# Limiting the outstanding indirect DMAs on the GpSimd queue in the expert scatter and gather loops

A Trainium2 kernel in raw Bass, reviewed for correctness before it was run.

## The reference

~~~python
import numpy as np
import jax
import jax.numpy as jnp
def _softmax(x, axis=-1):
    return jax.nn.softmax(x, axis=axis)
def _gelu(x):
    return jax.nn.gelu(x, approximate=True)
def _silu(x):
    return jax.nn.silu(x)
def _sigmoid(x):
    return jax.nn.sigmoid(x)
def _layernorm(x, axis=-1, eps=1e-05):
    m = jnp.mean(x, axis=axis, keepdims=True)
    v = jnp.var(x, axis=axis, keepdims=True)
    return (x - m) / jnp.sqrt(v + eps)
def _scatter_add(tgt, idx, src, axis=0):
    return tgt.at[idx].add(src)
def _segment_sum(src, seg, n):
    return jax.ops.segment_sum(src, seg, n)
kernel_name = 'mk_early_fusion_embed_d1_tok_img768_r4_cdc8c9'
def setup_inputs(seed: int=0):
    np.random.seed(seed)
    _w = jnp.asarray
    def _rec_inputs():
        import jax
        import jax.numpy as jnp
        _rk = jax.random.key(seed)
        x = -0.000348323 + 0.999952 * jax.random.normal(jax.random.fold_in(_rk, 1), (64, 3, 96, 96), jnp.float32)
        x_txt = jax.random.randint(jax.random.fold_in(_rk, 51), (64, 32), 0, 12564, jnp.int32)
        return (x, x_txt)
    x, x_txt = _rec_inputs()
    def _L0_tok_setup():
        import jax, jax.numpy as jnp
        import numpy as np
        PATCH = 16
        EMBED = 192
        IMG = 96
        CH = 3
        NP_ = (IMG // PATCH) ** 2
        key = jax.random.key(seed)
        k1, k2, k3 = jax.random.split(key, 3)
        x = jax.random.normal(k1, (32, CH, IMG, IMG), dtype=jnp.float32)
        in_feat = PATCH * PATCH * CH
        lim = 1.0 / np.sqrt(in_feat)
        W = jax.random.uniform(k2, (EMBED, in_feat), dtype=jnp.float32, minval=-lim, maxval=lim)
        b = jax.random.uniform(k3, (EMBED,), dtype=jnp.float32, minval=-lim, maxval=lim)
        pos = jnp.zeros((1, NP_, EMBED), dtype=jnp.float32)
        return {'x': x, 'W': W, 'b': b, 'pos': pos}
    _L0_tok_all = _L0_tok_setup()
    _L0_tok_in = {k: v for k, v in _L0_tok_all.items() if k in ('W', 'b', 'pos')}
    del _L0_tok_all
    def _L0_txt_setup():
        import jax, jax.numpy as jnp
        import numpy as np
        VOCAB = 50257
        FRONT = 768
        EMBED = 192
        key = jax.random.key(seed)
        k1, k2, k3, k4, k5, k6 = jax.random.split(key, 6)
        idxs = jax.random.randint(k1, (4, 1024), 0, VOCAB, dtype=jnp.int64 if jax.config.jax_enable_x64 else jnp.int32)
        tok_embed = jax.random.normal(k2, (VOCAB, FRONT), dtype=jnp.float32)
        lim1 = 1.0 / np.sqrt(FRONT)
        W1 = jax.random.uniform(k3, (EMBED, FRONT), minval=-lim1, maxval=lim1, dtype=jnp.float32)
        b1 = jax.random.uniform(k4, (EMBED,), minval=-lim1, maxval=lim1, dtype=jnp.float32)
        lim2 = 1.0 / np.sqrt(EMBED)
        W2 = jax.random.uniform(k5, (EMBED, EMBED), minval=-lim2, maxval=lim2, dtype=jnp.float32)
        b2 = jax.random.uniform(k6, (EMBED,), minval=-lim2, maxval=lim2, dtype=jnp.float32)
        return {'idxs': idxs, 'tok_embed': tok_embed, 'W1': W1, 'b1': b1, 'W2': W2, 'b2': b2}
    _L0_txt_all = _L0_txt_setup()
    _L0_txt_in = {k: v for k, v in _L0_txt_all.items() if k in ('tok_embed', 'W1', 'b1', 'W2', 'b2')}
    del _L0_txt_all
    def _L0_attn_setup():
        import jax, jax.numpy as jnp
        import numpy as np
        NUM_HEADS = 12
        BITS_W = 8
        BITS_A = 8
        BITS_S = 4
        EPS = 1.1920928955078125e-07
        def fq_weight(w):
            qmin, qmax = (-2 ** (BITS_W - 1), 2 ** (BITS_W - 1) - 1)
            mn = jnp.minimum(w.min(axis=1, keepdims=True), 0.0)
            mx = jnp.maximum(w.max(axis=1, keepdims=True), 0.0)
            scale = jnp.maximum((mx - mn) / float(qmax - qmin), EPS)
            zp = qmin - jnp.round(mn / scale)
            wq = jnp.clip(jnp.round(w / scale) + zp, qmin, qmax)
            return (wq - zp) * scale
        def fq_act(x):
            qmin, qmax = (-2 ** (BITS_A - 1), 2 ** (BITS_A - 1) - 1)
            mn = jnp.minimum(x.min(), 0.0)
            mx = jnp.maximum(x.max(), 0.0)
            scale = jnp.maximum((mx - mn) / float(qmax - qmin), EPS)
            zp = qmin - jnp.round(mn / scale)
            xq = jnp.clip(jnp.round(x / scale) + zp, qmin, qmax)
            return ((xq - zp) * scale, scale)
        def int_log_softmax(x, scale):
            x_int = x / scale
            x_int = x_int - x_int.max(axis=-1, keepdims=True)
            x0, n = (-0.6931, 30)
            x0_int = jnp.floor(x0 / scale)
            x_int = jnp.maximum(x_int, n * x0_int)
            q = jnp.floor(x_int / x0_int)
            r = x_int - x0_int * q
            c0 = 0.35815147
            b_int = jnp.floor(0.96963238 / c0 / scale)
            c_int = jnp.floor(1.0 / c0 / (scale * scale))
            z = r * (r + b_int) + c_int
            exp_int = jnp.clip(jnp.floor(z * jnp.exp2(n - q)), 0.0, None)
            exp_sum = exp_int.sum(axis=-1, keepdims=True)
            sm = jnp.round(exp_sum / exp_int)
            big = jnp.floor(jnp.log2(sm))
            big = jnp.where(sm - jnp.exp2(big) >= jnp.exp2(big - 1.0), big + 1.0, big)
            mask = big >= float(2 ** BITS_S)
            qlog = jnp.clip(big, 0.0, float(2 ** BITS_S - 1))
            return jnp.where(mask, 0.0, jnp.exp2(-qlog))
        key = jax.random.key(seed)
        ks = jax.random.split(key, 5)
        B, N, C = (16, 577, 192)
        return {'x': jax.random.normal(ks[0], (B, N, C), jnp.float32), 'w_qkv': jax.random.normal(ks[1], (3 * C, C), jnp.float32) * 0.02, 'b_qkv': jax.random.normal(ks[2], (3 * C,), jnp.float32) * 0.02, 'w_proj': jax.random.normal(ks[3], (C, C), jnp.float32) * 0.02, 'b_proj': jax.random.normal(ks[4], (C,), jnp.float32) * 0.02}
    _L0_attn_all = _L0_attn_setup()
    _L0_attn_in = {k: v for k, v in _L0_attn_all.items() if k in ('w_qkv', 'b_qkv', 'w_proj', 'b_proj')}
    del _L0_attn_all
    def _L0_ffn_setup():
        import jax, jax.numpy as jnp
        import numpy as np
        B, T, C = (4, 512, 192)
        E, K = (8, 2)
        def _mlp(x, wfc, wproj):
            h = jnp.square(jax.nn.relu(x @ wfc))
            return h @ wproj
        key = jax.random.key(seed)
        ks = jax.random.split(key, 6)
        s = 0.02
        return {'x': jax.random.normal(ks[0], (B, T, C), jnp.float32), 'w_fc_sh': jax.random.normal(ks[1], (C, C), jnp.float32) * s, 'w_proj_sh': jax.random.normal(ks[2], (C, C), jnp.float32) * s, 'w1': jax.random.normal(ks[3], (E, C, C), jnp.float32) * s, 'w2': jax.random.normal(ks[4], (E, C, C), jnp.float32) * s, 'router_w': jax.random.normal(ks[5], (E, C), jnp.float32) * s, 'balance_bias': jnp.zeros((E,), jnp.float32)}
    _L0_ffn_all = _L0_ffn_setup()
    _L0_ffn_in = {k: v for k, v in _L0_ffn_all.items() if k in ('w_fc_sh', 'w_proj_sh', 'w1', 'w2', 'router_w', 'balance_bias')}
    del _L0_ffn_all
    return {'x': x, 'x_txt': x_txt, 'L0_tok_W': _L0_tok_in['W'], 'L0_tok_b': _L0_tok_in['b'], 'L0_tok_pos': _L0_tok_in['pos'], 'L0_txt_tok_embed': _L0_txt_in['tok_embed'], 'L0_txt_W1': _L0_txt_in['W1'], 'L0_txt_b1': _L0_txt_in['b1'], 'L0_txt_W2': _L0_txt_in['W2'], 'L0_txt_b2': _L0_txt_in['b2'], 'L0_attn_w_qkv': _L0_attn_in['w_qkv'], 'L0_attn_b_qkv': _L0_attn_in['b_qkv'], 'L0_attn_w_proj': _L0_attn_in['w_proj'], 'L0_attn_b_proj': _L0_attn_in['b_proj'], 'L0_ffn_w_fc_sh': _L0_ffn_in['w_fc_sh'], 'L0_ffn_w_proj_sh': _L0_ffn_in['w_proj_sh'], 'L0_ffn_w1': _L0_ffn_in['w1'], 'L0_ffn_w2': _L0_ffn_in['w2'], 'L0_ffn_router_w': _L0_ffn_in['router_w'], 'L0_ffn_balance_bias': _L0_ffn_in['balance_bias']}
def reference(x, x_txt, L0_tok_W, L0_tok_b, L0_tok_pos, L0_txt_tok_embed, L0_txt_W1, L0_txt_b1, L0_txt_W2, L0_txt_b2, L0_attn_w_qkv, L0_attn_b_qkv, L0_attn_w_proj, L0_attn_b_proj, L0_ffn_w_fc_sh, L0_ffn_w_proj_sh, L0_ffn_w1, L0_ffn_w2, L0_ffn_router_w, L0_ffn_balance_bias):
    import jax
    import jax.numpy as jnp
    def _L0_tok_ref(x, W, b, pos):
        import jax, jax.numpy as jnp
        import numpy as np
        PATCH = 16
        EMBED = 192
        IMG = 96
        CH = 3
        NP_ = (IMG // PATCH) ** 2
        B, C, H, Wd = x.shape
        hp, wp = (H // PATCH, Wd // PATCH)
        patches = x.reshape(B, C, hp, PATCH, wp, PATCH)
        patches = patches.transpose(0, 2, 4, 1, 3, 5).reshape(B, hp * wp, C * PATCH * PATCH)
        out = jnp.einsum('bnf,ef->bne', patches, W) + b + pos
        return out
    def _L0_txt_ref(idxs, tok_embed, W1, b1, W2, b2):
        import jax, jax.numpy as jnp
        import numpy as np
        VOCAB = 50257
        FRONT = 768
        EMBED = 192
        x = tok_embed[idxs]
        x = jnp.einsum('bsf,ef->bse', x, W1) + b1
        x = jax.nn.gelu(x, approximate=False)
        x = jnp.einsum('bse,oe->bso', x, W2) + b2
        return x
    def _L0_attn_ref(x, w_qkv, b_qkv, w_proj, b_proj):
        import jax, jax.numpy as jnp
        import numpy as np
        NUM_HEADS = 12
        BITS_W = 8
        BITS_A = 8
        BITS_S = 4
        EPS = 1.1920928955078125e-07
        def fq_weight(w):
            qmin, qmax = (-2 ** (BITS_W - 1), 2 ** (BITS_W - 1) - 1)
            mn = jnp.minimum(w.min(axis=1, keepdims=True), 0.0)
            mx = jnp.maximum(w.max(axis=1, keepdims=True), 0.0)
            scale = jnp.maximum((mx - mn) / float(qmax - qmin), EPS)
            zp = qmin - jnp.round(mn / scale)
            wq = jnp.clip(jnp.round(w / scale) + zp, qmin, qmax)
            return (wq - zp) * scale
        def fq_act(x):
            qmin, qmax = (-2 ** (BITS_A - 1), 2 ** (BITS_A - 1) - 1)
            mn = jnp.minimum(x.min(), 0.0)
            mx = jnp.maximum(x.max(), 0.0)
            scale = jnp.maximum((mx - mn) / float(qmax - qmin), EPS)
            zp = qmin - jnp.round(mn / scale)
            xq = jnp.clip(jnp.round(x / scale) + zp, qmin, qmax)
            return ((xq - zp) * scale, scale)
        def int_log_softmax(x, scale):
            x_int = x / scale
            x_int = x_int - x_int.max(axis=-1, keepdims=True)
            x0, n = (-0.6931, 30)
            x0_int = jnp.floor(x0 / scale)
            x_int = jnp.maximum(x_int, n * x0_int)
            q = jnp.floor(x_int / x0_int)
            r = x_int - x0_int * q
            c0 = 0.35815147
            b_int = jnp.floor(0.96963238 / c0 / scale)
            c_int = jnp.floor(1.0 / c0 / (scale * scale))
            z = r * (r + b_int) + c_int
            exp_int = jnp.clip(jnp.floor(z * jnp.exp2(n - q)), 0.0, None)
            exp_sum = exp_int.sum(axis=-1, keepdims=True)
            sm = jnp.round(exp_sum / exp_int)
            big = jnp.floor(jnp.log2(sm))
            big = jnp.where(sm - jnp.exp2(big) >= jnp.exp2(big - 1.0), big + 1.0, big)
            mask = big >= float(2 ** BITS_S)
            qlog = jnp.clip(big, 0.0, float(2 ** BITS_S - 1))
            return jnp.where(mask, 0.0, jnp.exp2(-qlog))
        B, N, C = x.shape
        H = NUM_HEADS
        hd = C // H
        attn_scale = hd ** (-0.5)
        y = x @ fq_weight(w_qkv).T + b_qkv
        y, _ = fq_act(y)
        qkv = y.reshape(B, N, 3, H, hd).transpose(2, 0, 3, 1, 4)
        q, k, v = (qkv[0], qkv[1], qkv[2])
        attn = jnp.einsum('bhnd,bhmd->bhnm', q, k) * attn_scale
        attn, s_attn = fq_act(attn)
        attn = int_log_softmax(attn, s_attn)
        o = jnp.einsum('bhnm,bhmd->bhnd', attn, v)
        o = o.transpose(0, 2, 1, 3).reshape(B, N, C)
        o, _ = fq_act(o)
        o = o @ fq_weight(w_proj).T + b_proj
        o, _ = fq_act(o)
        return o
    def _L0_ffn_ref(x, w_fc_sh, w_proj_sh, w1, w2, router_w, balance_bias):
        import jax, jax.numpy as jnp
        import numpy as np
        B, T, C = (4, 512, 192)
        E, K = (8, 2)
        def _mlp(x, wfc, wproj):
            h = jnp.square(jax.nn.relu(x @ wfc))
            return h @ wproj
        Bx, Tx, Cx = x.shape
        shared = _mlp(x, w_fc_sh, w_proj_sh)
        xf = x.reshape(-1, Cx)
        logits = xf.astype(jnp.float32) @ router_w.T
        scores = jax.nn.sigmoid(logits)
        _, idx = jax.lax.top_k(scores + balance_bias, K)
        tw = jnp.take_along_axis(scores, idx, axis=-1)
        tw = tw / (tw.sum(-1, keepdims=True) + 1e-20)
        combine = (jax.nn.one_hot(idx, E, dtype=tw.dtype) * tw[..., None]).sum(1)
        h = jnp.square(jax.nn.relu(jnp.einsum('nc,ech->neh', xf, w1)))
        y = jnp.einsum('neh,ehc->nec', h, w2)
        routed = jnp.einsum('nec,ne->nc', y, combine)
        return shared + routed.reshape(Bx, Tx, Cx)
    h = _L0_tok_ref(x, L0_tok_W, L0_tok_b, L0_tok_pos)
    h = jnp.concatenate([h, _L0_txt_ref(x_txt, L0_txt_tok_embed, L0_txt_W1, L0_txt_b1, L0_txt_W2, L0_txt_b2)], axis=1)
    h = h + _L0_attn_ref(_layernorm(h, axis=-1), L0_attn_w_qkv, L0_attn_b_qkv, L0_attn_w_proj, L0_attn_b_proj)
    h = h + _L0_ffn_ref(_layernorm(h, axis=-1), L0_ffn_w_fc_sh, L0_ffn_w_proj_sh, L0_ffn_w1, L0_ffn_w2, L0_ffn_router_w, L0_ffn_balance_bias)
    return h
_drawn_inputs = setup_inputs
def setup_inputs(seed=0):
    import zlib
    import numpy as np
    out = dict(_drawn_inputs(seed))
    spreads = {'L0_tok_pos': (0.0, 0.1), 'L0_ffn_balance_bias': (0.0, 0.1)}
    factors = {'L0_txt_b1': 4.728, 'L0_attn_b_qkv': 4.367}
    for name, (base, spread) in spreads.items():
        noise = np.random.default_rng([zlib.crc32(name.encode()), seed]).standard_normal(out[name].shape)
        drawn = base * np.exp(spread * noise) if base else spread * noise
        out[name] = jnp.asarray(drawn.astype(out[name].dtype))
    for name, factor in factors.items():
        out[name] = (out[name] * factor).astype(out[name].dtype)
    return out
~~~

## The kernel before

This version passed the check below.

Parts that the change does not touch are left out, as marked.

~~~python
import math
from contextlib import ExitStack
import concourse.bass as bass
from concourse import mybir
F32 = mybir.dt.float32
F16 = mybir.dt.float16
BF16 = mybir.dt.bfloat16
I16 = mybir.dt.int16
U16 = mybir.dt.uint16
I32 = mybir.dt.int32
ALU = mybir.AluOpType
ACT = mybir.ActivationFunctionType
X = mybir.AxisListType.X
XY = mybir.AxisListType.XY
RMAX = bass.bass_isa.ReduceOp.max
P = 128
B = 64
C = 192
C1 = C - P
GRID = 6
PATCH = 16
NI = GRID * GRID
NT = 32
N = NI + NT
T = B * N
TT = T // P
H = 12
HD = C // H
MW = 6356
PAIRS = H // 2
NQ = 64
NL = N - NQ
FRONT = 768
KC = FRONT // P
SLOTS = 2 * PAIRS + 1
LEFT = 10
P_UNIT = 2.0 ** -111
F_UNIT = 2.0 ** 112 * (4.0 / 3.0) * (1.0 - 2.0 ** -9) * (1.0 + 2.0 ** -18)
QKW = 3 * NQ + N
E = 8
U = (E + 1) * C
UC = (U + P - 1) // P
TOP = 2
W2N = (E + 1) * 2 * C
WB = 2 * 2 * P + 2 * C
TILE = 256
ROUTED = TOP * T // TILE + E - 1
CAP = T + TILE
XROWS = E * CAP + (E - 1) * TILE
XW = 2 * C
WINDOWS = [(0, 5), (5, 12), (12, 17)]
SHARED_FIRST = 10
PAIRN = TT // 2
X_UNIT = 1024.0
H_UNIT = 2.0 ** -25
EPS_LN = 1e-5
EPS_Q = 1.1920928955078125e-07
MAGIC = 12582912.0
LN_EXP_SET = "natural_log_exp_and_others"
# ... lines 60 to 77 left out
def program(nc, x, x_txt, tok_W, tok_b, tok_pos, embed, W1, b1, W2, b2, w_qkv, b_qkv, w_proj, b_proj,
            w_fc_sh, w_proj_sh, w1, w2, router_w, balance_bias, ident_c, headmask_c, select_c, lower_c, out):
    ctx = ExitStack()
    with ctx:
        def sb(name, shape, dt=F32):
            return ctx.enter_context(nc.sbuf_tensor(name, shape, dt))
        sems = {}
        def sem(name):
            if name not in sems:
                sems[name] = ctx.enter_context(nc.semaphore(name))
# ... lines 88 to 103 left out
        h_dram = nc.dram_tensor("h_rows", [T, C], F32, kind="Internal").ap()
        w_dram = nc.dram_tensor("w_split", [P, 2 * (E + 1) * WB], F16, kind="Internal").ap()
        xg = nc.dram_tensor("x_by_expert", [XROWS, XW], F16, kind="Internal").ap()
        yg = nc.dram_tensor("y_by_tile", [ROUTED * TILE, C], F32, kind="Internal").ap()
# ... lines 108 to 110 left out
        M = sb("M", [P, MW])
        ps = ctx.enter_context(nc.psum_tensor("ps", [P, 8, 512], F32))
# ... lines 113 to 142 left out
        WROWS = [([(0, P, 0)], 0), ([(C, P, 0)], P), ([(P, C1, 0), (C + P, C1, C1)], 2 * P),
                 ([(2 * C, 96, 0)], 2 * C), ([(2 * C + 96, 96, 0)], 2 * C + 96),
                 ([(3 * C, 96, 0)], 0), ([(3 * C + 96, 96, 0)], 96)]
        WJ = [(parts[-1][1] + parts[-1][2], at) for parts, at in WROWS]
# ... lines 147 to 168 left out
        VQ = R0[0:N, 0:B * C // 2].bitcast(BF16).rearrange("p (b c) -> p b c", b=B)
        QTW = 2 * NQ + NL + N
        qt = R0[:, 3 * T:3 * T + 4 * 8 * QTW // 2].bitcast(F16).rearrange("p (a k b w) -> p a k b w", a=2, k=2, b=8)
        vt = R0[0:N, B * C // 2:B * C].bitcast(F16).rearrange("p (b c) -> p b c", b=B)
        CW = SLOTS * N
# ... lines 174 to 198 left out
        PW = r0(CW // 2, I16)
        wv = [slots(r0(CW)) for _ in range(2)]
        L = [slots(r0(CW)) for _ in range(2)]
# ... lines 202 to 204 left out
        PT = [r1(SLOTS * P // 2, BF16)[0:N].rearrange("p (s q) -> p s q", s=SLOTS) for _ in range(2)]
        ident_h = r1(P // 2, F16)
        minus_a = r1(P // 2, F16)
        S = misc(3 * 2 * SLOTS).rearrange("p (a k s) -> p a k s", a=2, k=3)
# ... lines 209 to 218 left out
        PARTS = [(0, 4, 0), (2, 3, 8)]
# ... lines 220 to 222 left out
        HALVES = [range(0, 7), range(7, SLOTS)]
        pPT = ps[0:N, 4, 0:7 * P // 2].bitcast(BF16).rearrange("p (s q) -> p s q", s=7)
        rem = ps[:, 6:8, :].rearrange("p a c -> p (a c)")[:, 0:CW]
        REM = [slice(0, 512), slice(512, CW)]
# ... lines 227 to 229 left out
        WS = (E + 1) * WB
# ... lines 231 to 245 left out
        XS = R0[:, T + TT * C:T + TT * C + 3 * T // 2].bitcast(F16).rearrange("p (k t) -> p k t", k=3)
        ZT = R0[:, 0:XW].bitcast(F16).rearrange("p (a c) -> p a c", a=2)
        gb = R0[:, 384:384 + 4 * 4 * C].rearrange("p (a i k c) -> p a i k c", a=4, i=2, k=TOP)
        hs = R1[:, 0:1024].rearrange("p (a m t) -> p a m t", a=2, m=2)
        hr = R1[:, 8704:9728].rearrange("p (a m t) -> p a m t", a=2, m=2)
# ... lines 251 to 257 left out
        best = R1[:, 7280:7280 + 14]
        slotf = R1[:, 7294:7294 + TT * TOP].rearrange("p (i k) -> p i k", k=TOP)
        slotm, ym, later = (R1[:, 7362 + 272 * k:7362 + 272 * (k + 1)].rearrange("p (i e) -> p i e", e=E) for k in range(3))
        chosen, picked = (R1[:, 9728 + 544 * k:9728 + 544 * (k + 1)].rearrange("p (i k e) -> p i k e", k=TOP, e=E) for k in range(2))
        w1a = R0[:, 13824:13824 + 2 * U]
        w2a = R1[:, 8456:8456 + W2N].rearrange("p (e m c) -> p e m c", e=E + 1, m=2)
        rw_rows = R1[0:E, 11912:11912 + C + C1]
        WN = 1152
# ... lines 266 to 269 left out
        WCH = [w1a[:, WN * k:WN * (k + 1)] for k in range(3)] + [w2f[:, WN * k:WN * (k + 1)] for k in range(3)]
        WCH_AT = [(0, 2), (0, 5), (1, 3), (2, 1), (2, 4), (3, 2)]
        WCH_DMAS = [4, 8, 4, 2, 2, 2]
        wsplit = R2[:, 0:WS].bitcast(F16)
        ws = [R2[:, WS // 2 * k:WS // 2 * (k + 1)].bitcast(F16) for k in range(2)]
        NQE = 3 * E
# ... lines 276 to 286 left out
        mask = misc(TT * E // 2, BF16).rearrange("p (i e) -> p i e", e=E)
        wt = misc(TT * TOP).rearrange("p (i k) -> p i k", k=TOP)
        wsum_ = misc(2 * 14).rearrange("p (k i) -> p k i", k=2)
        y_slot = misc(TT * TOP, I32).rearrange("p (i k) -> p i k", k=TOP)
        start_row = misc(NQE).rearrange("p (w e) -> p w e", e=E)
        slot = misc(TT * TOP, I32).rearrange("p (i k) -> p i k", k=TOP)
        base = misc(4 * E).rearrange("p (w e) -> p w e", w=4)
        full = misc(4 * E).rearrange("p (w e) -> p w e", w=4)
# ... lines 295 to 310 left out
        EMBED_TURNS = len(turns)
# ... lines 312 to 318 left out
        OPARTS = [(0, 14, 0, True), (0, 14, 0, False), (14, 26, 0, True), (14, 26, 0, False),
                  (0, 14, 1, True), (0, 14, 1, False), (14, 28, 1, True), (14, 28, 1, False),
                  (26, 32, 0, True), (26, 32, 0, False), (28, 32, 1, True), (28, 32, 1, False)]
        OCH = [slice(t, min(t + 512, T)) for t in range(0, T, 512)]
        WBLK = [slice(2 * a, 2 * b) for a, b in WINDOWS]
        SEQ = [("s", i) for i in range(SHARED_FIRST)] + [("r", t) for t in range(ROUTED)] + [("s", i) for i in range(SHARED_FIRST, PAIRN)]
        UNITS = len(SEQ)
        LAG = 3
        READY = [(TOP * P * w.stop + E * (TILE - 1)) // TILE for w in WBLK[:-1]] + [ROUTED]
# ... lines 328 to 333 left out
        COMBINE_AT = []
# ... lines 335 to 337 left out
        COMBINE_AT = [math.ceil(at) for at in COMBINE_AT]
        STEPS = max(UNITS + LAG + 1, COMBINE_AT[-1] + 3)
# ... lines 340 to 344 left out
        QKPARTS = [(yqk[:, 0].rearrange("p (b n) -> p b n", n=N), yqk[:, 1].rearrange("p (b n) -> p b n", n=N),
# ... lines 346 to 351 left out
        def _(sp):
# ... lines 353 to 389 left out
                sp.dma_start(w2a[rows, E, 1, :], w_proj_sh[P:C, :]).then_inc(sem("ffn_w"), 16)
            sp.dma_start(rw_rows[:, 0:C], router_w).then_inc(sem("ffn_w"), 16)
            sp.dma_start(rw_rows[:, C:2 * P], router_w[:, P:C]).then_inc(sem("ffn_w"), 16)
            sp.dma_start(bbrow, balance_bias.partition_broadcast(P)).then_inc(sem("ffn_c"), 16)
            sp.dma_start(lower, lower_c.partition_broadcast(P)).then_inc(sem("ffn_c"), 16)
            sp.dma_start(ones_s, select_c[3 * E, E * C:E * C + P].partition_broadcast(P)).then_inc(sem("ffn_c"), 16)
            hv = h_dram.rearrange("(b n) c -> b n c", n=N)
            def store_text(t, par, half):
                sp.wait_ge(sem("h_added"), t + 1)
                sp.dma_start(hv[bass.ds(t * 4, 4), NI:N, :], tstage[:, par, :]).then_inc(sem(f"t_stored{par}"), 16)
            pipeline(sp, [(store_text, 0)], 16)
            for q in (2, 3):
                sp.wait_ge(sem("by_patch_a"), q - 1)
                sp.wait_ge(sem("by_patch_b"), q - 1)
                load_images(q)
            def store_split(k):
                sp.wait_ge(sem("w_low"), k + 1)
                for hl_ in range(2):
                    to = w_dram[:, hl_ * 2 * WS // 2:(hl_ + 1) * 2 * WS // 2].rearrange("p (e x) -> p e x", x=WB)
                    if k < 3:
                        src = wst[:, k % 2, hl_, :].rearrange("p (e c) -> p e c", c=C)
                        for a in range(2):
                            lo, hi = max(6 * k, (E + 1) * a), min(6 * k + 6, (E + 1) * (a + 1))
                            if lo < hi:
                                e, s_ = slice(lo - (E + 1) * a, hi - (E + 1) * a), slice(lo - 6 * k, hi - 6 * k)
                                sp.dma_start(to[:, e, 2 * P * a:2 * P * a + C], src[:, s_, :]).then_inc(sem(f"w_stored{k % 2}"), 16)
                                sp.dma_start(to[:, e, 2 * P * a + C:2 * P * (a + 1)], src[:, s_, P:C]).then_inc(sem(f"w_stored{k % 2}"), 16)
                    else:
                        sp.dma_start(to[:, 3 * (k - 3):3 * (k - 2), 4 * P:WB],
                                     wst[:, k % 2, hl_, :].rearrange("p (e c) -> p e c", c=2 * C)).then_inc(sem(f"w_stored{k % 2}"), 16)
            for q in range(4):
                for k in range(len(WCH)):
                    if WCH_AT[k][0] == q:
                        store_split(k)
                sp.wait_ge(sem("h_added"), 16 + GRID * (q + 1))
                sp.dma_start(hv[16 * q:16 * q + 16, 0:NI, :].rearrange("b (h w) c -> b h (w c)", w=GRID),
                             hstage[:, q % 2].rearrange("p w c -> p (w c)")).then_inc(sem(f"h_stored{q % 2}"), 16)
            sp.wait_ge(sem("bias_later"), 16 * 6)
            for a in range(2):
                sp.wait_ge(sem(f"h_stored{a}"), 32)
                sp.wait_ge(sem(f"t_stored{a}"), 128)
            barrier(sp, "sp")
            for q in range(4):
                sp.dma_start(hb[:, 16 * q:16 * q + 16, :],
                             hv[16 * q:16 * q + 16].rearrange("b n c -> n b c")).then_inc(sem(f"hb{q}"), 16)
            barrier(sp, "sp")
            def load_seqs(par, b, n):
                sp.dma_start(st0[:, par, 0:n], QK0[:, b, :]).then_inc(sem(f"st_qk{par}"), 16)
                sp.dma_start(st1[:, par, 0:n, 0:3 * NQ], QK1[0:C1, b, 0:3 * NQ]).then_inc(sem(f"st_qk{par}"), 16)
                sp.dma_start(st1[:, par, 0:n, 3 * NQ:QKW], QK1[C1:P, b, 3 * NQ:QKW]).then_inc(sem(f"st_qk{par}"), 16)
            def load_four(g, par, half):
                if par == 0:
                    sp.wait_ge(sem("qk_chunk"), half + 1)
                else:
                    wait(sp, "scored", (g - 1) * 2)
                load_seqs(par, bass.ds(g * 4, 4), 4)
            def load_two(g, par, half):
                wait(sp, "scored", 32 + g - 1)
                load_seqs(par, bass.ds(g * 2, 2), 2)
            pipeline(sp, [(load_four, 0)], 16)
            barrier(sp, "sp")
            def spread_v(g, par, half):
                wait(sp, "o_summed", g - 1)
                for b in range(2):
                    for a in range(2):
                        sp.dma_start(stv[:, par, b, a].rearrange("p (j h d) -> p j h d", h=2, d=HD)[:, :, a, :],
                                     VQ[:, bass.ds(g * 2 + b, 1), :].rearrange("p o (j h d) -> p (o j) h d", h=2, d=HD)[:, :, a, :]).then_inc(sem(f"v_spread{par}"), 16)
            def load_rest(g, par, half):
                if not (isinstance(g, int) and g == 31):
                    return
                for k in range(2):
                    sp.wait_ge(sem(f"st_qk{k}"), 24 * 48)
                for a in range(2):
                    sp.wait_ge(sem(f"w_stored{a}"), 16 * sum(WCH_DMAS[a::2]))
                sp.dma_start(hf, h_dram.rearrange("(i p) c -> p i c", p=P)).then_inc(sem("hf"), 16)
                sp.dma_start(wsplit, w_dram).then_inc(sem("w_split"), 16)
            sp.wait_ge(sem("v_cleared"), 1)
            pipeline(sp, [(load_two, 0), (spread_v, 4), (load_rest, 4)], 32)
            barrier(sp, "sp")
            sp.wait_ge(sem("zeros"), 1)
            for k in range(E - 1):
                at = E * CAP + TILE * k
                sp.dma_start(xg[at:at + TILE, :].rearrange("(a p) c -> p a c", p=P), ZT).then_inc(sem("x_zeroed"), 16)
            sp.wait_ge(sem("w_split"), 16)
            sp.wait_ge(sem("table"), 1)
            for e in range(E):
                at = sp.value_load(pad_at[0:1, e:e + 1], min_val=0, max_val=(E - 1) * CAP + T)
                sp.dma_start(xg[bass.ds(at, TILE), :].rearrange("(a p) c -> p a c", p=P), ZT).then_inc(sem("x_zeroed"), 16)
            sp.wait_ge(sem("x_zeroed"), 16 * (2 * E - 1))
            sp.wait_ge(sem("scattered"), 16 * TOP * TT)
            ov = out.rearrange("b n c -> (b n) c").rearrange("(i p) c -> p i c", p=P)
            def load_tile(t):
                wait(sp, "tile_turned", t - 3)
                at = sp.value_load(table[t:t + 1, 1:2], min_val=0, max_val=XROWS - TILE)
                sp.dma_start(xr[:, t % 4], xg[bass.ds(at, TILE), :].rearrange("(a p) c -> p a c", p=P)).then_inc(sem(f"xr{t % 4}"), 16)
            def store_tile(t):
                sp.wait_ge(sem("y_out"), t + 1)
                sp.dma_start(yg[TILE * t:TILE * (t + 1), :].rearrange("(a p) c -> p a c", p=P), yr[:, t % 4]).then_inc(sem(f"yr{t % 4}"), 16)
            def store(i):
                sp.wait_ge(sem("combined"), i + 1)
                sp.dma_start(ov[:, 2 * i:2 * i + 2, :], hf[:, 2 * i:2 * i + 2, :]).then_inc(sem("out_stored"), 16)
            for t in range(3):
                load_tile(t)
            for u in range(SHARED_FIRST, STEPS + 2):
                t = u - SHARED_FIRST
                if t + 3 < ROUTED:
                    load_tile(t + 3)
                if 0 <= t - LAG - 1 < ROUTED:
                    store_tile(t - LAG - 1)
                for i in range(PAIRN):
                    if COMBINE_AT[i] == u - 1:
                        store(i)
            sp.wait_ge(sem("out_stored"), 16 * PAIRN)
        @block.gpsimd
        def _(pool):
            pool.dma_start(idx, x_txt.rearrange("b s -> (b s)").rearrange("(t p) -> p t", p=P),
                           allow_slow_non_contiguous=True).then_inc(sem("idx"), 16)
            pool.wait_ge(sem("idx"), 16)
            for t in range(16):
                if t >= 2:
                    pool.wait_ge(sem("pat_psum"), t - 1)
                pool.indirect_dma_start(emb[:, t % 2, :], None, embed,
                                        bass.IndirectOffsetOnAxis(ap=idx[:, t:t + 1], axis=0)).then_inc(sem(f"emb{t % 2}"), 16)
            pool.wait_ge(sem("w_max"), 1)
            pool.partition_all_reduce(sc[:, G2:G4 + 1], sc[:, W_M1:W_M3 + 1], P, RMAX).then_inc(sem("w_reduced"), 1)
            barrier(pool, "pool")
            def reduce_pair(k, name):
                pool.wait_ge(sem(name), 1)
                pool.partition_all_reduce(sc[:, G0:G0 + 2], sc[:, k:k + 2], P, RMAX).then_inc(sem("reduced"), 1)
            def normalise(g, par, half):
                pool.wait_ge(sem("ln_done"), 1 if isinstance(g, int) and g < 4 else 2)
                wait(pool, "x_psum", g - 1)
                b4 = bass.ds(g * 4, 4)
                v = xn[:, par, :, 0:C]
                pool.tensor_tensor(v, hb[:, b4, :], mv[:, b4, 0:1].to_broadcast([N, 4, C]), ALU.subtract).then_inc(sem("centred"), 1)
                pool.wait_ge(sem("centred"), g + 1)
                pool.tensor_tensor(v, v, rs[:, 2, b4].unsqueeze(2).to_broadcast([N, 4, C]), ALU.mult).then_inc(sem("xn"), 1)
            def v_bias(g, par, half):
                pool.wait_ge(sem("v_scaled"), g * 2 + 2)
                v = yv[:, bass.ds(g * 4, 4), :]
                pool.tensor_tensor(v, v, bvrow[0:N, :].unsqueeze(1).to_broadcast([N, 4, C]), ALU.add).then_inc(sem("v_stored"), 1)
            pipeline(pool, [(normalise, 0), (v_bias, 2)], 16)
            reduce_pair(Q_MX, "q_minmax")
            barrier(pool, "pool")
            def leftovers(c, par, half):
                pool.wait_ge(sem("q_rounded"), c + 1)
                for k, (_, _, QK, rows, _) in enumerate(QKPARTS):
                    if k == 1:
                        wait(pool, "scored", 4 * c - 2)
                    last = pool.tensor_tensor(QK[rows, bass.ds(c * 8, 8), 2 * NQ:3 * NQ].rearrange("p b (h i) -> p b h i", i=NL),
                                              qt[rows, par, k, :, 2 * NQ:2 * NQ + NL].unsqueeze(2).to_broadcast([rows.stop, 8, 16, NL]),
                                              headmask[rows, k, :].unsqueeze(1).unsqueeze(3).to_broadcast([rows.stop, 8, 16, NL]),
                                              ALU.mult)
                last.then_inc(sem("qk_chunk"), 1)
            pipeline(pool, [(leftovers, 0)], 8)
            reduce_pair(A_MX, "a_minmax")
            barrier(pool, "pool")
            def relative(g, par, half):
                pool.wait_ge(sem("log_sum"), g + 1)
                pool.wait_ge(sem("log_w"), g + 1)
                pool.tensor_tensor(L[par], L[par], S[:, par, 1, :].unsqueeze(2).to_broadcast([P, SLOTS, N]),
                                   ALU.subtract).then_inc(sem("relative"), 1)
            pool.memset(stv, 0.0).then_inc(sem("v_cleared"), 1)
            pipeline(pool, [(relative, 2)], 32)
            barrier(pool, "pool")
            reduce_pair(O_MX, "o_minmax")
            pool.wait_ge(sem("reduced"), 3)
            for t in OCH:
                pool.memset(oq[1][C1:P, t], 1.0).then_inc(sem("o_ones"), 1)
            pool.wait_ge(sem("y2_minmax"), 1)
            pool.partition_all_reduce(sc[:, G0:G0 + 2], sc[:, Y_MX:Y_MX + 2], P, RMAX).then_inc(sem("reduced"), 1)
            pool.memset(ZT, 0.0).then_inc(sem("zeros"), 1)
            for w, (first, end) in enumerate(WINDOWS):
                pool.wait_ge(sem("slots"), w + 1)
                for n in range(2 * first, 2 * end):
                    for k in range(TOP):
                        pool.indirect_dma_start(xg, bass.IndirectOffsetOnAxis(ap=slot[:, n, k:k + 1], axis=0), rows2[:, n, :], None).then_inc(sem("scattered"), 16)
            pool.wait_ge(sem("y_slots"), 1)
            for i in range(PAIRN):
                ready = READY[window_of(i)]
                for a in range(4):
                    pool.wait_ge(sem(f"yr{a}"), 16 * len(range(a, ready, 4)))
                wait(pool, "combined", i - 3)
                for j in range(2):
                    for k in range(TOP):
                        pool.indirect_dma_start(gb[:, i % 4, j, k, :], None, yg[0:TILE * ready, :],
                                                bass.IndirectOffsetOnAxis(ap=y_slot[:, 2 * i + j, k:k + 1], axis=0)).then_inc(sem(f"gathered{i % 4}"), 16)
        @block.scalar
        def _(act):
            def copy(out_, in_):
                return act.activation(out_, in_, ACT.Copy)
            def ident_(out_, in_, scale=1.0, bias=0.0):
                return act.activation(out_, in_, ACT.Identity, scale=scale, bias=bias)
            act.wait_ge(sem("consts"), 48)
            copy(ident_b[:, :], ident[:, :]).then_inc(sem("ident_b"), 1)
            copy(ident_f[:, :], ident[:, :])
            for n in range(EMBED_TURNS):
                _, rows, cols, dst = turns[n]
                act.wait_ge(sem("w_psum"), n + 1)
                copy(dst, ps[0:rows, n % 2, 0:cols]).then_inc(sem("w_turned"), 1)
            def turned_text(t, par, half):
                act.wait_ge(sem("pat_psum"), t + 1)
                wait(act, "z_psum", t - 1)
                copy(patT[:, par, 0:384], ps[:, 2 * par, 0:384]).then_inc(sem("patT_a"), 1)
            def gelu(t, par, half):
                act.wait_ge(sem("z_psum"), t + 1)
                wait(act, "h_out", t - 1)
                for m in range(2):
                    last = act.activation(zT[:, par, m, :], ps[0:96, 6 + par, m * P:(m + 1) * P], ACT.Gelu, bias=biases[0:96, m:m + 1])
                last.then_inc(sem("zT"), 1)
            act.wait_ge(sem("bias_b1"), 16)
            pipeline(act, [(turned_text, 0), (gelu, 1)], 16)
            def by_patch(q, c):
                act.wait_ge(sem(f"ximg{q % 2}"), 48 * (q // 2 + 1))
                if q >= 2:
                    act.wait_ge(sem("pat_psum"), 16 + (q - 1) * GRID)
                copy(xp[:, q % 2, c].rearrange("p (w r v) -> p w r v", w=GRID, v=PATCH),
                     ximg[:, q % 2, c].rearrange("p (r w v) -> p w r v", w=GRID, v=PATCH)).then_inc(sem("by_patch_a"), 1)
            def split_high(k):
                raw = WCH[k]
                act.wait_ge(sem("w_unit"), 1)
                wait(act, f"w_stored{k % 2}", 16 * sum(WCH_DMAS[k % 2:k:2]))
                chain(act, "scalar_step", ident_(raw, raw, scale=s1(W_S1 if k < 3 else W_S2)))
                copy(wst[:, k % 2, 0, :], raw).then_inc(sem("w_high"), 1)
            by_patch(0, 0)
            for q in range(4):
                if q < 3:
                    by_patch(q + 1, 0)
                for wp in range(GRID):
                    n = 16 + q * GRID + wp
                    act.wait_ge(sem("pat_psum"), n + 1)
                    act.wait_ge(sem("h_out"), n - 1)
                    copy(patT[:, n % 2, 0:288], ps[:, 2 * (n % 2), 0:288]).then_inc(sem("patT_a"), 1)
                    if (q, wp) in WCH_AT:
                        split_high(WCH_AT.index((q, wp)))
            act.wait_ge(sem("rw_psum"), 1)
            chain(act, "scalar_step", ident_(rwT, ps[:, 6, 0:2 * E].rearrange("p (k e) -> p k e", k=2), scale=s1(W_S3)))
            copy(rws[0], rwT).then_inc(sem("rw_high"), 1)
            barrier(act, "act")
            act.wait_ge(sem("ln_var"), 1)
            act.activation(rs[:, 1, 0:16], rs[:, 0, 0:16], ACT.Sqrt).then_inc(sem("ln_sqrt"), 1)
            def twice(g, par, half):
                act.wait_ge(sem("xn"), g + 1)
                copy(xn[:, par, :, C:2 * P], xn[:, par, :, P:C]).then_inc(sem("xn_twice"), 1)
            def x_high(g, par, half):
                act.wait_ge(sem("x_psum"), g + 1)
                wait(act, "v_psum", (g - 1) * 2)
                act.activation(xT[:, par, 0:3:2, :], ps[:, 0:2, 0:272], ACT.Copy, scale=X_UNIT).then_inc(sem("x_high"), 1)
            def evac_qk(g, par, half):
                act.wait_ge(sem("qk_psum"), g + 1)
                cols = bass.ds(g * 272, 272)
                for j in range(3):
                    last = ident_(yqk[:, j, cols], ps[:, 2 + j, 0:272], scale=wscale[:, j:j + 1], bias=biases[:, 2 + j:3 + j])
                last.then_inc(sem("qk_stored"), 1)
            def more_roots(g, par, half):
                if isinstance(g, int) and g == 3:
                    act.wait_ge(sem("ln_var"), 2)
                    act.activation(rs[:, 1, 16:B], rs[:, 0, 16:B], ACT.Sqrt).then_inc(sem("ln_sqrt"), 1)
            pipeline(act, [(twice, 0), (x_high, 0), (evac_qk, 1), (more_roots, 0)], 16)
            barrier(act, "act")
            def to_halves(c, par, half):
                wait(act, "qk_chunk", c - 1)
                b8 = bass.ds(c * 8, 8)
                for k, (q, kk, _, rows, krows) in enumerate(QKPARTS):
                    t = qt[:, par, k]
                    for dst, src, r, scale in ((t[rows, :, 0:NQ], q[rows, b8, 0:NQ], rows, Q_EV),
                                               (t[rows, :, NQ:2 * NQ], q[rows, b8, 0:NQ], rows, Q_OD),
                                               (t[rows, :, 2 * NQ:2 * NQ + NL], q[rows, b8, NQ:N], rows, Q_INV),
                                               (t[krows, :, 2 * NQ + NL:QTW], kk[krows, b8, :], krows, Q_INV)):
                        last = ident_(dst, src, scale=sc[r, scale:scale + 1], bias=sc[r, T2:T2 + 1])
                last.then_inc(sem("q_added"), 1)
            pipeline(act, [(to_halves, 0)], 8)
            act.wait_ge(sem("qk_chunk"), 8)
            for n in range(2):
                bs = slice(32 * n, 32 * n + 32)
                ident_(vt[:, bs, :], yv[:, bs, :], scale=s1(Q_INV, N), bias=s1(T2, N)).then_inc(sem("v_added"), 1)
            barrier(act, "act")
            ident_(rmq[:, :, :], rowmax[:, :, :], scale=s1(A_KK), bias=s1(A_M16)).then_inc(sem("rmq"), 1)
            def squares(g, par, half):
                for k, cols in enumerate(REM):
                    act.wait_ge(sem("rem"), g * 2 + k + 1)
                    act.activation(rem[:, cols], rem[:, cols], ACT.Square, bias=s1(A_BH)).then_inc(sem("sq"), 1)
            def log_weights(g, par, half):
                act.wait_ge(sem("w"), g + 1)
                wait(act, "ratio", g - 1)
                act.activation(flat(L[par]), flat(wv[par]), ACT.Ln, scale=s1(A_LN)).then_inc(sem("log_w"), 1)
            def log_sums(g, par, half):
                act.wait_ge(sem("wsum"), g + 1)
                act.activation(S[:, par, 1, :], S[:, par, 0, :], ACT.Ln, scale=s1(A_LN)).then_inc(sem("log_sum"), 1)
            def ratios(g, par, half):
                act.wait_ge(sem("relative"), g + 1)
                wait(act, "rounded", g - 1)
                act.activation(whole[par], flat(L[par]), ACT.Exp, scale=-1.0).then_inc(sem("ratio"), 1)
            def evac_pt(g, par, k):
                act.wait_ge(sem("pt_psum"), g * 2 + k + 1)
                if k == 0:
                    wait(act, "o_summed", g - 1)
                h = HALVES[k]
                copy(PT[par][:, h.start:h.stop, :], pPT[:, 0:len(h), :]).then_inc(sem("PT"), 1)
            def evac_first(g, par, half):
                evac_pt(g, par, 0)
            def evac_second(g, par, half):
                evac_pt(g, par, 1)
            def evac_o(g, par, half):
                act.wait_ge(sem("o_summed"), g + 1)
                b = bass.ds(g * 2, 2)
                act.activation(oT[0].rearrange("p (b n) -> p b n", n=N)[:, b, :], pO[:, :, 0, :], ACT.Copy, scale=1.0 / P_UNIT)
                act.activation(oT[1].rearrange("p (b n) -> p b n", n=N)[:, b, :], pO[0:C1, :, 1, :], ACT.Copy,
                               scale=1.0 / P_UNIT).then_inc(sem("o_out"), 1)
            act.preload_act_table_set(LN_EXP_SET)
            pipeline(act, [(ratios, 3), (log_weights, 2), (squares, 1), (log_sums, 2), (evac_first, 4), (evac_o, 6), (evac_second, 4)], 32)
            barrier(act, "act")
            act.wait_ge(sem("o_scalars"), 1)
            for c, t in enumerate(OCH):
                n = t.stop - t.start
                wait(act, "oq", c - 1)
                ident_(o16[c % 2][:, 0, 0:n], oT[0][:, t], scale=s1(O_SC), bias=s1(T2))
                ident_(o16[c % 2][0:C1, 1, 0:n], oT[1][:, t], scale=s1(O_SC, C1), bias=s1(T2, C1)).then_inc(sem("o_added"), 1)
            act.wait_ge(sem("y_scalars"), 1)
            def y_whole(i):
                wait(act, "hf2", i - 2)
                ident_(q16[:, i % 3], y2[:, 2 * i:2 * i + 2, :], scale=s1(Y_INV), bias=s1(T2)).then_inc(sem("y_added"), 1)
            def roots(k):
                t = WBLK[k]
                act.wait_ge(sem("ln2_var"), k + 1)
                act.activation(rs2[:, 1, t], rs2[:, 0, t], ACT.Sqrt).then_inc(sem("ln2_sqrt"), 1)
            def x2_high(i):
                act.wait_ge(sem("xf"), i + 1)
                copy(rows2[:, 2 * i:2 * i + 2, 0:C], xf[:, i % 2]).then_inc(sem("x2_high"), 1)
            def x2_out(i):
                act.wait_ge(sem("x2_psum"), i + 1)
                copy(XS[:, :, 2 * P * i:2 * P * (i + 1)],
                     ps[:, 4 + i % 2, :].bitcast(F16)[:, 0:6 * P].rearrange("p (k t) -> p k t", k=3)).then_inc(sem("X"), 1)
            def sigmoids(w):
                t = WBLK[w]
                act.wait_ge(sem("routed"), WINDOWS[w][1])
                act.activation(scores[:, t, :], ps[:, 6, t.start * E:t.stop * E].rearrange("p (i e) -> p i e", e=E), ACT.Sigmoid, scale=s1(W_RU)).then_inc(sem("sigmoid"), 1)
            def x2_window(w):
                first, end = WINDOWS[w]
                for i in range(first, end + 1):
                    if i < end:
                        x2_high(i)
                    if i > first:
                        x2_out(i - 1)
            for i in range(8):
                y_whole(i)
            roots(0)
            y_whole(8)
            y_whole(9)
            x2_window(0)
            sigmoids(0)
            for i in range(10, 14):
                y_whole(i)
            roots(1)
            y_whole(14)
            y_whole(15)
            x2_window(1)
            sigmoids(1)
            y_whole(16)
# ... lines 749 to 778 left out
        def _(dve):
# ... lines 780 to 1064 left out
            def distances(g, par, half):
                dve.wait_ge(sem("scored"), 32 + g + 1)
                wait(dve, "rem", g * 2 - 2)
                D = Dq[par]
# ... lines 1069 to 1073 left out
            def clamp(g, par, half):
                dve.wait_ge(sem("dist"), g + 1)
                D = flat(Dq[par][:, 0:SLOTS])
# ... lines 1077 to 1204 left out
            def choose(w):
# ... lines 1206 to 1211 left out
                ch(tt(bi, s, bbrow.unsqueeze(1).to_broadcast(wide), ALU.add))
                for k in range(TOP):
                    ch(dve.tensor_reduce(m, bi, X, ALU.max))
                    ch(tt(ti, bi, m.unsqueeze(2).to_broadcast(wide), ALU.is_equal))
# ... lines 1216 to 1220 left out
                tt(mask[:, t, :], at[:, :, 0, :], at[:, :, 1, :], ALU.add).then_inc(sem("mask"), 1)
                ch(tt(got, at, s.unsqueeze(2).to_broadcast([P, n, TOP, E]), ALU.mult))
                ch(dve.tensor_reduce(wt[:, t, :], got, X, ALU.add))
                ch(dve.tensor_reduce(wsum_[:, 0, 0:n], wt[:, t, :], X, ALU.add))
                ch(ts(wsum_[:, 0, 0:n], wsum_[:, 0, 0:n], 1e-20, None, ALU.add))
                ch(dve.reciprocal(wsum_[:, 1, 0:n], wsum_[:, 0, 0:n]))
                ch(ts(wsum_[:, 1, 0:n], wsum_[:, 1, 0:n], s1(W_U), None, ALU.mult))
                ch(tt(wt[:, t, :], wt[:, t, :], wsum_[:, 1, 0:n].unsqueeze(2).to_broadcast([P, n, TOP]), ALU.mult))
            def place(w):
                t = WBLK[w]
# ... lines 1231 to 1235 left out
                ch(tt(slotm[:, t, :], rank[:, 0:n, :], base[:, w, :].unsqueeze(1).to_broadcast([P, n, E]), ALU.add))
                ch(tt(picked[:, 0:n], chosen[:, t], slotm[:, t, :].unsqueeze(2).to_broadcast([P, n, TOP, E]), ALU.mult))
                ch(dve.tensor_reduce(slotf[:, 0:n, :], picked[:, 0:n], X, ALU.add))
                ch(dve.tensor_copy(slot[:, t, :], slotf[:, 0:n, :]))
# ... lines 1240 to 1270 left out
            def y_rows():
# ... lines 1272 to 1274 left out
                for w in (1, 2):
# ... lines 1276 to 1278 left out
                    ch(tt(ym, ym, later, ALU.subtract))
                ch(tt(picked, chosen, ym.unsqueeze(2).to_broadcast([P, TT, TOP, E]), ALU.mult))
                ch(dve.tensor_reduce(slotf, picked, X, ALU.add))
                ch(dve.tensor_copy(y_slot, slotf))
# ... lines 1283 to 1325 left out
            def combine(i):
                dve.wait_ge(sem(f"gathered{i % 4}"), 16 * 2 * TOP * (i // 4 + 1))
                dve.wait_ge(sem("shared_in"), i + 1)
                for k in range(TOP):
                    for j in range(2):
                        h, w = hf[:, 2 * i + j, :], wt[:, 2 * i + j, k:k + 1]
# ... lines 1332 to 1347 left out
        def _(pe):
# ... lines 1349 to 1470 left out
            def remainders(g, par, half):
                pe.wait_ge(sem("quot"), g + 1)
                wait(pe, "w", g)
                D = flat(Dq[par][:, 0:SLOTS])
# ... lines 1475 to 1625 left out
_INS = ['x', 'x_txt', 'L0_tok_W', 'L0_tok_b', 'L0_tok_pos', 'L0_txt_tok_embed', 'L0_txt_W1', 'L0_txt_b1', 'L0_txt_W2',
# ... lines 1627 to 1644 left out
def kernel(**inputs):
# ... lines 1646 to 1651 left out
    for name, a in [(n, inputs[n]) for n in _INS] + list(constants().items()):
        a = _np.ascontiguousarray(a)
        arrays[f"in_{name}_dram"] = a
        args.append(nc.dram_tensor(f"in_{name}_dram", a.shape, _mybir.dt.from_np(a.dtype), kind="ExternalInput").ap())
    args.append(nc.dram_tensor("out_0_dram", (B, N, C), _mybir.dt.float32, kind="ExternalOutput").ap())
# ... lines 1657 to 1660 left out
~~~

## The change

The routed feed-forward stage scatters token rows into `xg` by expert slot and later gathers expert outputs from `yg`, all by indirect DMA issued from GpSimd. The change bounds how many of these transfers are outstanding. A block of scatters is issued only once all but the preceding block should have landed, and a group of four gathers only once the previous group has landed. Data, addresses and increments stay as they were, and only waits are added on the issuing engine.

~~~diff
--- before.py
+++ after.py
@@ -561,16 +561,19 @@
             pool.memset(ZT, 0.0).then_inc(sem("zeros"), 1)
             for w, (first, end) in enumerate(WINDOWS):
                 pool.wait_ge(sem("slots"), w + 1)
                 for n in range(2 * first, 2 * end):
+                    wait(pool, "scattered", 16 * TOP * (n - 1))
                     for k in range(TOP):
                         pool.indirect_dma_start(xg, bass.IndirectOffsetOnAxis(ap=slot[:, n, k:k + 1], axis=0), rows2[:, n, :], None).then_inc(sem("scattered"), 16)
             pool.wait_ge(sem("y_slots"), 1)
             for i in range(PAIRN):
                 ready = READY[window_of(i)]
                 for a in range(4):
                     pool.wait_ge(sem(f"yr{a}"), 16 * len(range(a, ready, 4)))
                 wait(pool, "combined", i - 3)
+                if i >= 1:
+                    pool.wait_ge(sem(f"gathered{(i - 1) % 4}"), 16 * 2 * TOP * ((i - 1) // 4 + 1))
                 for j in range(2):
                     for k in range(TOP):
                         pool.indirect_dma_start(gb[:, i % 4, j, k, :], None, yg[0:TILE * ready, :],
                                                 bass.IndirectOffsetOnAxis(ap=y_slot[:, 2 * i + j, k:k + 1], axis=0)).then_inc(sem(f"gathered{i % 4}"), 16)
~~~

## The check

The check is the build for the chip, then a run in the instruction-level simulator with its race detector on. The run must end, and the outputs must be finite and agree with the reference within bounds. The ways it can end:

A. it passes
B. a data race: two accesses to the same memory (SBUF, PSUM or DRAM) that nothing orders, a PSUM bank conflict among them
C. a semaphore race: a wait that different increments can meet, or an increment or clear that is not ordered with a wait and can change what the wait sees
D. deadlock or hang: instructions wait on each other for ever, whether the build finds the cycle, the simulator stops, or the run times out
E. NaN or inf turns up in an output or on the way
F. wrong values: finite, but they differ from the reference by more than the check allows
G. a read of memory that was never written or still holds another tile's data, or an access out of bounds
H. the build refuses the kernel: no space, an operand or instruction that the hardware rules do not allow, or a check of the builder such as low-precision accumulation
I. the chip stops the program with an error

## The review, before the run

The edit adds waits only. No access moves ahead of anything it used to follow, so no new data race, out-of-range access or wrong value can come from it directly. The risk lies in what the new waits prove and whether they can always be met.

**Gather wait.** Trip i waits on `gathered{(i - 1) % 4}` for `16 * 2 * TOP * ((i - 1) // 4 + 1)`.
- Each trip issues 2 × TOP = 4 DMAs of 16, which is 64 on its slot's semaphore.
- At i = 1 the wait is `gathered0 >= 64`, with exactly 64 issued. At i = 5 it is `gathered0 >= 128`, with exactly 128 issued by trips 0 and 4.
- The next user of the slot, trip i + 3, comes later in the same instruction stream. Every wait therefore asks for all that has been issued, and only one set of increments can meet it.
- DVE's wait in `combine` on the same semaphore is undisturbed, because a `wait_ge` does not consume the value.
- There is no cycle. The gathers of i - 1 are already issued and depend on nothing that GpSimd does afterwards.

**Scatter wait, count.** `wait(pool, "scattered", 16 * TOP * (n - 1))` sits in a loop whose n runs 0..9, 10..23, 24..33 without a gap (TT = 34).
- Each n issues TOP = 2 DMAs, so 32 increments.
- n = 0 asks for -32 and n = 1 asks for 0. The helper's body is not shown, but existing calls such as `wait(sp, "tile_turned", t - 3)` already pass such values.
- n = 2 asks for 32 of 64 issued, n = 3 for 64 of 96, and n = 33 for 1024 of 1056.
- The count is always reachable, so there is no deadlock. SP's final `sp.wait_ge(sem("scattered"), 16 * TOP * TT)` still equals the total of 1088.

**Scatter wait, meaning.** This place deserves the least trust.
- Before n = 2, four scatters are in flight, all on the single semaphore `scattered`, and the wait asks for half of their increments.
- No wait orders block 1's increments after block 0's. A mixture of partial engine increments from all four can meet the wait while a block 0 transfer is unfinished.
- The Trainium skill, "DMA: Bandwidth & Descriptors", states that a DMA's engines finish independently and that two in-flight DMAs sharing a semaphore make an intermediate threshold meaningless. It asks for one semaphore per in-flight slot. Issuing from the same queue does not make a partial count on the shared semaphore prove that the earlier DMA has landed.
- The same holds on every trip from n = 2 to n = 33, since 32 increments of block n - 1 are always unaccounted for when the wait is evaluated.

The rest of the shown kernel avoids this form. `emb{t % 2}`, `xr{t % 4}`, `yr{t % 4}`, `st_qk{par}`, `hb{q}` and `gathered{i % 4}` split by slot. `x_zeroed` and `out_stored` are waited on only in total. The wait on `yr{a}` can be below the final total, but there each later store to a slot should follow completion of the earlier one through reuse of `yr`, so its increments are ordered. `scattered` was also waited on only in total before this edit.

No data hangs on the new wait: `rows2[:, n, :]` is a separate source per n, and the total wait still guards the reads of `xg`. Numbers would come out right. A detector that checks only memory accesses would stay silent, while one that checks semaphore waits should report the ambiguity at n = 2.

**Other checks.**
- Shapes, dtypes, slot indices and PSUM use are untouched.
- The largest semaphore value is unchanged, and no new semaphore is allocated.
- Slower issue on GpSimd delays consumers but starves none, since `slots` and `y_slots` come from DVE and do not depend on `scattered`.

Splitting the semaphore as `scattered{n % 2}`, with the wait at trip n asking for all earlier increments of that parity, would make the throttle exact. SP's final wait would then cover both.

Chances: A 25%, B 2%, C 68%, D 2%, E 0.5%, F 0.5%, G 0.5%, H 1%, I 0.5%.

Forecast: C.

## The result

The version failed with a semaphore race.

~~~text
SemaphoreRace: Pool (I-1683) waits for semaphore $138 scattered >= 32, which can be met by Pool (I-1671) (incremented it to 16), Pool (I-1674) (incremented it to 32) and also by Pool (I-1677) (incremented it to 48), Pool (I-1680) (incremented it to 64): on hardware the wait may pass after either.
~~~

## The repair

A later version passed the same check. Against the failing version:

~~~diff
--- before.py
+++ after.py
@@ -470,19 +470,20 @@
             for k in range(E - 1):
                 at = E * CAP + TILE * k
                 sp.dma_start(xg[at:at + TILE, :].rearrange("(a p) c -> p a c", p=P), ZT).then_inc(sem("x_zeroed"), 16)
             sp.wait_ge(sem("w_split"), 16)
             sp.wait_ge(sem("table"), 1)
             for e in range(E):
                 at = sp.value_load(pad_at[0:1, e:e + 1], min_val=0, max_val=(E - 1) * CAP + T)
                 sp.dma_start(xg[bass.ds(at, TILE), :].rearrange("(a p) c -> p a c", p=P), ZT).then_inc(sem("x_zeroed"), 16)
             sp.wait_ge(sem("x_zeroed"), 16 * (2 * E - 1))
-            sp.wait_ge(sem("scattered"), 16 * TOP * TT)
+            for k in range(2):
+                sp.wait_ge(sem(f"scattered{k}"), 16 * TOP * TT // 2)
             ov = out.rearrange("b n c -> (b n) c").rearrange("(i p) c -> p i c", p=P)
             def load_tile(t):
                 wait(sp, "tile_turned", t - 3)
                 at = sp.value_load(table[t:t + 1, 1:2], min_val=0, max_val=XROWS - TILE)
                 sp.dma_start(xr[:, t % 4], xg[bass.ds(at, TILE), :].rearrange("(a p) c -> p a c", p=P)).then_inc(sem(f"xr{t % 4}"), 16)
             def store_tile(t):
                 sp.wait_ge(sem("y_out"), t + 1)
                 sp.dma_start(yg[TILE * t:TILE * (t + 1), :].rearrange("(a p) c -> p a c", p=P), yr[:, t % 4]).then_inc(sem(f"yr{t % 4}"), 16)
             def store(i):
@@ -556,21 +557,21 @@
             pool.wait_ge(sem("reduced"), 3)
             for t in OCH:
                 pool.memset(oq[1][C1:P, t], 1.0).then_inc(sem("o_ones"), 1)
             pool.wait_ge(sem("y2_minmax"), 1)
             pool.partition_all_reduce(sc[:, G0:G0 + 2], sc[:, Y_MX:Y_MX + 2], P, RMAX).then_inc(sem("reduced"), 1)
             pool.memset(ZT, 0.0).then_inc(sem("zeros"), 1)
             for w, (first, end) in enumerate(WINDOWS):
                 pool.wait_ge(sem("slots"), w + 1)
                 for n in range(2 * first, 2 * end):
-                    wait(pool, "scattered", 16 * TOP * (n - 1))
+                    wait(pool, f"scattered{n % 2}", 16 * TOP * (n // 2))
                     for k in range(TOP):
-                        pool.indirect_dma_start(xg, bass.IndirectOffsetOnAxis(ap=slot[:, n, k:k + 1], axis=0), rows2[:, n, :], None).then_inc(sem("scattered"), 16)
+                        pool.indirect_dma_start(xg, bass.IndirectOffsetOnAxis(ap=slot[:, n, k:k + 1], axis=0), rows2[:, n, :], None).then_inc(sem(f"scattered{n % 2}"), 16)
             pool.wait_ge(sem("y_slots"), 1)
             for i in range(PAIRN):
                 ready = READY[window_of(i)]
                 for a in range(4):
                     pool.wait_ge(sem(f"yr{a}"), 16 * len(range(a, ready, 4)))
                 wait(pool, "combined", i - 3)
                 if i >= 1:
                     pool.wait_ge(sem(f"gathered{(i - 1) % 4}"), 16 * 2 * TOP * ((i - 1) // 4 + 1))
                 for j in range(2):
~~~

## Which parts matter

Each of these was run through the same check:

- only the part of the repair at lines 479 to 479 (from `sp.wait_ge(sem("scattered"), 16 * TOP * TT)`) of the failing version: failed with a semaphore race, as before
- only the part of the repair at lines 565 to 567 (from `wait(pool, "scattered", 16 * TOP * (n - 1))`) of the failing version: deadlocked ("DeadlockException: Deadlock detected! / simulate(): machine quiescent with 5 timeline(s) still parked — deadlock: /   core 0 I-1910: parked on SemWait { wait: SyncWait { sync_type: semaphore, id: 145, ant_name: Some("yr0"), wait_mode: sem_ge_imm, wait_value: Some(80), wait_reg: None }, receive_overhead_ns: 8 }")

## Why

**The fault.** Two lines make it together. The wait is `wait(pool, "scattered", 16 * TOP * (n - 1))`, and every scatter ends in `.then_inc(sem("scattered"), 16)`. All scatters share one semaphore, and the wait asks for a value below what has already been issued on it.

**The arithmetic.** TOP is 2, so each trip n adds 32. Trip 0 issues two scatters and trip 1 two more, with nothing between them that waits for either. At trip 2 the wait asks for 16 * 2 * 1 = 32 while 64 are issued. The value 32 occurs only at n = 2.

In the message, I-1671 (to 16) and I-1674 (to 32) are therefore the scatters of trip 0. I-1677 (to 48) and I-1680 (to 64) are those of trip 1. The wait is meant to say "trip 0 has landed", but the increments of trip 1 can meet it just as well. The tool reports exactly that, at the first trip where it can occur. By the same count trips 3 to 33 have the same excess of 32, but no run shows them: the message names the wait for 32 alone.

Before the change the only wait on `scattered` shown was SP's, for `16 * TOP * TT` = 1088. That is the total of all 68 scatters, so no other set of increments can meet it.

**The repair.** Pool's lines split the semaphore by parity and wait on `f"scattered{n % 2}"` for `16 * TOP * (n // 2)`. At n = 2 that is `scattered0` >= 32, with exactly 32 issued on it. At n = 3 it is `scattered1` >= 32, again exactly 32. At n = 4 it is 64 of 64. Each wait asks for everything issued on its semaphore, so it proves what it claims. This is a cure and not a silencing: the limit of two trips in flight now holds.

SP's line has to follow the rename. Each parity has 17 trips of 32, which is 544, and `16 * TOP * TT // 2` is 544.

**The runs of parts.**
- SP's line alone leaves Pool's wait unchanged, and the race remains.
- Pool's lines alone deadlock. SP's old wait on `scattered` stands before its `load_tile` and `store_tile` calls, and nothing increments that semaphore any more. The stores increment `yr{a}`. Pool's gather loop comes after its scatters and waits on `yr{a}`.
- In that deadlock the printed wait is `yr0` for 80. READY for the first window is (2560 + 2040) // 256 = 17, and 16 * len(range(0, 17, 4)) is 80, which fits Pool's first gather. So Pool waits for SP's stores, and SP waits for increments that never come.

Both parts are needed: Pool's lines remove the race, and SP's line keeps the rename consistent.

**Not involved.** The added wait on `gathered{(i - 1) % 4}` stays as it was in the passing version.

**Not settled.** The deadlock text prints one of five parked timelines and does not name its engine. That SP is parked on `scattered`, and that the printed wait is Pool's, is inferred from the code and the number.

## On a chip

On a chip the wait could pass while a scatter of an earlier block is unfinished, because, as the Trainium skill's "DMA: Bandwidth & Descriptors" says, DMA engines finish independently and an intermediate value of a shared semaphore does not tell which data landed. The intended limit on outstanding scatters would then not hold. No wrong output follows from the code shown, since SP still waits for the full 1088 before it loads from `xg`, and nothing shown depends on the limit itself.

## The review in hindsight

The review was right on the letter, the place and the trip. The deciding step was to compare the wait with what had been issued: "Before n = 2, four scatters are in flight, all on the single semaphore `scattered`, and the wait asks for half of their increments." The message gives the same four increments and the same threshold of 32.

It also separated the two new waits correctly. It showed that the gather wait asks for all that has been issued, and that wait is still present in the version that passed. Its proposed split, `scattered{n % 2}` with SP's final wait covering both, is the repair that passed.

It left 25% on a pass without giving a reason, though it notes that a detector that checks only memory accesses would stay silent.

## What to carry to other kernels

When a wait is added to limit DMAs in flight, compare its threshold with the total already issued on that semaphore at that point. If more has been issued than is asked for, and nothing orders the later increments after the earlier ones, the wait does not prove which transfers landed. Give each in-flight slot its own semaphore and wait for all that was issued on it. When a semaphore is split or renamed, change every wait on it, since the run that changed the increments and Pool's own wait but not SP's wait deadlocked.
